# A change to a kernel

A Trainium2 kernel in raw Bass. Each change is traced through the code before it is run; then its result is given, and at the end why.

## The inputs

The reference program's inputs, by name, type and shape:

~~~text
L0_attn_x: float32 [1, 2048, 128]
L0_attn_Wq: float32 [16, 128, 64]
L0_attn_Wk: float32 [16, 128, 64]
L0_attn_Wv: float32 [16, 128, 64]
L0_attn_Wp: float32 [1024, 128]
L0_attn_bp: float32 [128]
L0_attn_rel_table: float32 [33, 16]
L0_ffn_w_gate: float32 [352, 128]
L0_ffn_w_up: float32 [352, 128]
L0_ffn_w_down: float32 [128, 352]
~~~

## The kernel

This version passes the check below. Parts that the changes do not touch are left out, as marked.

~~~python
from contextlib import ExitStack
import concourse.bass as bass
from concourse import mybir
F32 = mybir.dt.float32
F16 = mybir.dt.float16
BF16 = mybir.dt.bfloat16
I32 = mybir.dt.int32
ALU = mybir.AluOpType
ACT = mybir.ActivationFunctionType
AX = mybir.AxisListType
RMAX = bass.bass_isa.ReduceOp.max
P = 128
T = 2048
C = 128
H = 16
D = 64
I = 352
BLOCK = 16
MAX_REL = 16
NT = T // P
NC4 = T // 512
NCH = T // 256
BAND = P + MAX_REL
VW = 2 * D + 2
BIG = 2.0 ** 100
EPS = 1e-5
GROUPS = []
# ... lines 28 to 31 left out
NG = len(GROUPS)
LAST_GROUP = [max(g for g in range(NG) if GROUPS[g][0] == c) for c in range(NCH)]
def group_columns(g):
    _, tiles = GROUPS[g]
    return tiles[-1][1] + tiles[-1][2]
def band_regions(g):
    c, tiles = GROUPS[g]
    out = []
    for j, col, _ in tiles:
        if j == 2 * c:
            out.append((col, BAND, 0))
        if j == 2 * c + 1:
            out.append((col, P, 0))
        if j == 2 * c - 1:
            out.append((col, MAX_REL, P))
    return out
BANDED = [g for g in range(NG) if band_regions(g)]
N_BAND = sum(len(band_regions(g)) for g in range(NG))
def bands_through(g):
    return sum(len(band_regions(x)) for x in range(g + 1))
def max_items():
    pieces = [(i, n) for i in range(NT) for n in range((i + 1) // 4)]
    items = []
    for a, b in zip(pieces[::2], pieces[1::2]):
        items.append(([(a[0], 512 * a[1], 512, 0), (b[0], 512 * b[1], 512, 512)], [4 * a[0] + a[1], 4 * b[0] + b[1]]))
    for tiles, keys, pitch in (((2, 6), 384, 512), ((10, 14), 384, 512), ((1, 5, 9, 13), 256, 256), ((0, 4, 8, 12), 128, 128)):
        items.append(([(i, 512 * ((i + 1) // 4), keys, pitch * n) for n, i in enumerate(tiles)],
                      [4 * i + (i + 1) // 4 for i in tiles]))
    return items
MAX_ITEMS = max_items()
NM = len(MAX_ITEMS)
MAX_SLOT = {}
_n = 0
for _s in range(3, 17):
    for _k in range(2 if _s >= 13 else 1):
        MAX_SLOT.setdefault(_s, []).append(_n)
        _n += 1
assert _n == NM
PROJ_SLOT = {0: [0], 1: [1], 2: [2], 3: [3]}
MB_SLOT = {17: [0], 18: [1], 19: [2, 3]}
M16_SLOT = 16
LAG = 3
POOL_LO = {g for g in range(NG) if g in (2, 4, 6, 9, 12, 14, 17)}
def lows_through(g, pool):
    return sum(1 for x in range(g + 1) if (x in POOL_LO) == pool)
def misc_events(u, heads=10 ** 9):
    h, s = divmod(u, NG)
    prep = h + 1 < heads
    hh, g = divmod(u - LAG - 1, NG)
    tr = [("tr", hh, LAST_GROUP.index(g))] if g in LAST_GROUP and hh % 2 == 1 and hh > 0 else []
    mbs = [("mb", h + 1, c) for c in MB_SLOT.get(s, []) if prep]
    proj = [("proj", h + 1, c) for c in PROJ_SLOT.get(s, []) if prep]
    return (tr + proj) if proj else mbs[:1] + tr + mbs[1:]
def event_before(u, n, heads):
    if n:
        return misc_events(u, heads)[n - 1]
    u -= 1
    while not misc_events(u, heads):
        u -= 1
    return misc_events(u, heads)[-1]
def layer_kernel(nc, x, wq, wk, wv, wp, bp, rel_table, w_gate, w_up, w_down, out):
    band_dram = nc.dram_tensor("band_scratch", (2, H, P * (BAND + 1)), F32, kind="Internal").ap()
    with ExitStack() as ctx:
        def sb(name, shape, dt=F32):
            return ctx.enter_context(nc.sbuf_tensor(name, shape, dt))
        def pb(name, cols):
            return ctx.enter_context(nc.psum_tensor(name, [P, cols], F32))
        def sem(name):
            return ctx.enter_context(nc.semaphore(name))
        st = [pb("scoresT0", 1024), pb("scoresT1", 1024)]
        mx = pb("max_scores", 1024)
        ov = pb("out_acc", 512)
        misc = pb("misc", 512)
# ... lines 105 to 112 left out
        t_hi = sb("qk_hi", [P, T], F16)
        t_lo = sb("qk_lo", [P, T], F16)
        ops = sb("score_operands", [P, 8, T], F16)
        ma = [ops[:, p, :] for p in (0, 1)]
        sa = [ops[:, 2 + p, :] for p in (0, 1)]
        mb = [ops[:, 4 + p, :] for p in (0, 1)]
        sc = [ops[:, 6 + p, :] for p in (0, 1)]
        pr = sb("probs", [P, 4, 1024])
        pp = sb("probs_parts", [P, 8, 1024], F16)
        ph = [pp[:, b, :] for b in range(4)]
        pl = [pp[:, 4 + b, :] for b in range(4)]
        on = sb("out_pair", [P, NT, P])
        mxp = sb("max_parts", [P, NT, 4])
        mxt = sb("max_tiles", [P, NT])
        m16 = sb("max16", [P, NT], F16)
        rden = sb("rden", [P, 2])
        id32 = sb("id32", [P, P])
# ... lines 130 to 152 left out
        e_scale = k8[:, 1:2]
# ... lines 154 to 163 left out
        def ot(pair):
            v = vo[:].rearrange("p (q two) n -> p q (two n)", two=2)
            return v[:, bass.ds(pair, 1), 0:T].rearrange("p q n -> p (q n)")
        x_in, w_in, wv_in, t_in, small_in = sem("x_in"), sem("w_in"), sem("wv_in"), sem("t_in"), sem("small_in")
        consts = sem("consts")
# ... lines 169 to 171 left out
        bmax_ready, bfac_ready = sem("bmax_ready"), sem("bfac_ready")
        v_ready, v_hi, v_lo = sem("v_ready"), sem("v_hi"), sem("v_lo")
        wquant, wt_ready, wt_done = sem("wquant"), sem("wt_ready"), sem("wt_done")
# ... lines 175 to 177 left out
        proj_ready, qk_hi, qk_lo = sem("proj_ready"), sem("qk_hi_done"), sem("qk_lo_done")
        shuf = [sem(f"shuffled{c}") for c in range(NC4)]
        mx_filled, mx_reduced, m16_ready = sem("mx_filled"), sem("mx_reduced"), sem("m16_ready")
        mxt_ready = sem("mxt_ready")
        mb_ready, mb_done = sem("mb_ready"), sem("mb_done")
        st_ready, exp_done, hi_done = sem("st_ready"), sem("exp_done"), sem("hi_done")
        band_done, lo_dve, lo_pool = sem("band_done"), sem("lo_dve"), sem("lo_pool")
        pv_done, rden_ready, norm_done = sem("pv_done"), sem("rden_ready"), sem("norm_done")
        tr_ready, tr_done = sem("tr_ready"), sem("tr_done")
# ... lines 187 to 193 left out
        def at(i, h, per, k):
            return i * (2 * per) + (h * per + k)
        def held(eng, value):
            if not isinstance(value, int):
                eng.compute_val(value)
            return value
        def load_w(sp, i, h):
            p = h % 2
            for n, w in enumerate((wq, wk)):
                src = w[bass.ds(i * 2 + h, 1), :, :].rearrange("o c d -> (o c) d")
                sp.dma_start(wqk[p][:, D * n:D * n + D], src).then_inc(w_loaded[p], 16)
        def shuffle(sp, i, h):
            p = h % 2
            parts = [held(sp, at(i, h, NC4, c + 1)) for c in range(NC4)]
            free = held(sp, at(i, h - 1, NG, 1)) if h else 0
            for c in range(NC4):
                cols = slice(512 * c, 512 * c + 512)
                sp.wait_ge(qk_lo, parts[c])
                if h:
                    sp.wait_ge(st_ready, free)
                for dst, src in ((ma[p][0:D], t_hi[0:D]), (ma[p][D:P], t_hi[0:D]), (sa[p][0:D], t_hi[D:P]),
                                 (sa[p][D:P], t_lo[D:P]), (mb[p][0:D], t_lo[0:D]), (sc[p][0:D], t_hi[D:P])):
                    sp.dma_start(dst[:, cols], src[:, cols]).then_inc(shuf[c], 16)
        def load_v(sp, i, h):
            p = h % 2
            if h >= 1:
                sp.wait_ge(pv_done, at(i, h - 1, NG, 1))
            src = v16[:, bass.ds(i * 2 + h, 1), :, :].rearrange("p o t w -> p (o t w)")
            sp.dma_start(vs[p][:, :], src).then_inc(v_loaded[p], 16)
        def misc_free(pe, i, event):
            kind, h, c = event
            if kind == "proj":
                pe.wait_ge(qk_lo, at(i, h, NC4, c + 1))
            elif kind == "mb":
                pe.wait_ge(mb_done, at(i, h, NC4, c + 1))
            else:
                pe.wait_ge(tr_done, i * NCH + ((h - 1) // 2 * NCH + c + 1))
        def project(pe, i, h, c):
            p = h % 2
            pe.wait_ge(w_loaded[p], i * 32 + (h // 2 + 1) * 32)
            pe.matmul(misc[:, 0:512], wqk[p][:], xt[:, 512 * c:512 * c + 512], start=True, stop=True).then_inc(proj_ready, 1)
        def max_fill(pe, i, h, n):
            p = h % 2
            segs, _ = MAX_ITEMS[n]
            for c in range(max(t for t, _, _, _ in segs) // 4 + 1):
                pe.wait_ge(shuf[c], i * 192 + 96 * (h + 1))
            if h or n:
                pe.wait_ge(mx_reduced, at(i, h, NM, n))
            for t, key, keys, col in segs:
                end = (t + 1) * P
                own = key <= t * P < key + keys
                beside = not own and key <= t * P - MAX_REL < key + keys
                last = pe.matmul(mx[:, col:col + keys], ma[p][:, t * P:t * P + P], sa[p][:, key:key + keys],
                                 start=True, stop=not (own or beside))
                if own:
                    a = max(key, t * P - MAX_REL) if t else 0
                    b0 = a - (t * P - MAX_REL)
                    last = pe.matmul(mx[:, col + a - key:col + end - key], idb[:],
                                     bias_max[:, bass.ds(i * 2 + h, 1), b0:BAND].rearrange("p o n -> p (o n)"),
                                     start=False, stop=True)
                if beside:
                    a = t * P - MAX_REL
                    last = pe.matmul(mx[:, col + a - key:col + keys], idb[:],
                                     bias_max[:, bass.ds(i * 2 + h, 1), 0:MAX_REL].rearrange("p o n -> p (o n)"),
                                     start=False, stop=True)
            last.then_inc(mx_filled, 1)
        def spread_max(pe, i, h, c):
            pe.wait_ge(m16_ready, at(i, h, 1, 1))
            for n in range(4):
                t = 4 * c + n
                last = pe.matmul(misc[:, P * n:P * n + P], m16[:, t:t + 1].to_broadcast([P, P]), id16[:],
                                 start=True, stop=True)
            last.then_inc(mb_ready, 1)
        def scores(pe, i, h, g):
            p, b = h % 2, g % 2
            c, tiles = GROUPS[g]
            if h or g >= 2:
                pe.wait_ge(exp_done, at(i, h, NG, g - 1))
            for n in range(c // 2 + 1):
                pe.wait_ge(shuf[n], i * 192 + 96 * (h + 1))
            pe.wait_ge(mb_done, at(i, h, NC4, c // 2 + 1))
            for j, col, w in tiles:
                q0 = 256 * c + 256 - w
                diagonal = j >= 2 * c
                o = st[b][:, col:col + w]
                keys = slice(j * P, j * P + P)
                pe.matmul(o, sa[p][:, keys], ma[p][:, q0:q0 + w], start=True, stop=False)
                last = pe.matmul(o, sc[p][:, keys], mb[p][:, q0:q0 + w], start=False, stop=not diagonal)
                if diagonal:
                    last = pe.matmul(st[b][:, col:col + P], idb[:], mask_t[:], start=False, stop=True)
            last.then_inc(st_ready, 1)
        def weigh(pe, i, h, g):
            p, b = h % 2, g % 4
            c, tiles = GROUPS[g]
            first = g == 0 or GROUPS[g - 1][0] != c
            if first:
                pe.wait_ge(v_loaded[p], i * 16 + (h // 2 + 1) * 16)
                if h or c:
                    pe.wait_ge(norm_done, at(i, h, NCH, c))
            pe.wait_ge(hi_done, at(i, h, NG, g + 1))
            if g in POOL_LO:
                pe.wait_ge(lo_pool, at(i, h, lows_through(NG - 1, True), lows_through(g, True)))
            else:
                pe.wait_ge(lo_dve, at(i, h, lows_through(NG - 1, False), lows_through(g, False)))
            start = first
            for j, col, w in tiles:
                v_hi1 = vs[p][:, j * VW:j * VW + D + 1]
                v_low = vs[p][:, j * VW + D + 1:j * VW + 2 * D + 1]
                for n in range(w // P):
                    a = n + 2 - w // P
                    o = ov[:, a * (D + 1):a * (D + 1) + D + 1]
                    end = j == 2 * c + a
                    pe.matmul(o, ph[b][:, col + P * n:col + P * n + P], v_hi1, start=start, stop=False,
                              skip_group_check=True)
                    start = False
                    pe.matmul(o, pl[b][:, col + P * n:col + P * n + P], v_hi1, start=False, stop=end,
                              skip_group_check=True)
                    last = pe.matmul(o[:, 0:D], ph[b][:, col + P * n:col + P * n + P], v_low, start=False, stop=end,
                                     skip_group_check=True)
            last.then_inc(pv_done, 1)
        def turn_out(pe, i, h, c):
            pe.wait_ge(norm_done, at(i, h, NCH, c + 1))
            for n in range(2):
                last = pe.transpose(misc[:, P * n:P * n + P], on[:, 2 * c + n, :], id32[:])
            last.then_inc(tr_ready, 1)
        def qk_high(act, i, h, c):
            act.wait_ge(proj_ready, at(i, h, NC4, c + 1))
            if h:
                act.wait_ge(shuf[c], i * 192 + 96 * h)
            act.activation(t_hi[:, 512 * c:512 * c + 512], misc[:, 0:512], ACT.Copy, scale=s_q).then_inc(qk_hi, 1)
        def keep_max(act, i, h, c):
            act.wait_ge(mb_ready, at(i, h, NC4, c + 1))
            if h:
                act.wait_ge(st_ready, at(i, h - 1, NG, 1))
            act.activation(mb[h % 2][D:P, 512 * c:512 * c + 512], misc[D:P, 0:512], ACT.Copy).then_inc(mb_done, 1)
        def keep_out(act, i, h, c):
            act.wait_ge(tr_ready, i * NCH + ((h - 1) // 2 * NCH + c + 1))
            act.activation(ot(i + (h - 1) // 2)[:, 256 * c:256 * c + 256], misc[:, 0:256], ACT.Copy).then_inc(tr_done, 1)
        def exps(act, i, h, g):
            act.wait_ge(st_ready, at(i, h, NG, g + 1))
            if h or g >= 4:
                act.wait_ge(pv_done, at(i, h, NG, g - 3))
            n = group_columns(g)
            act.activation(pr[:, g % 4, 0:n], st[g % 2][:, 0:n], ACT.Exp, scale=e_scale).then_inc(exp_done, 1)
        def prob_high(act, i, h, g):
            act.wait_ge(exp_done, at(i, h, NG, g + 1))
            if g in BANDED:
                act.wait_ge(band_done, at(i, h, N_BAND, bands_through(g)))
            n = group_columns(g)
            act.activation(ph[g % 4][:, 0:n], pr[:, g % 4, 0:n], ACT.Copy).then_inc(hi_done, 1)
        def band(pool, i, h, g):
            if g not in BANDED:
                return
            probs = held(pool, at(i, h, NG, g + 1))
            for col, w, b0 in band_regions(g):
                o = pr[:, g % 4, col:col + w]
                f = bias_factor[:, bass.ds(i * 2 + h, 1), b0:b0 + w].rearrange("p o n -> p (o n)")
                pool.wait_ge(bfac_ready, 1)
                pool.wait_ge(exp_done, probs)
                pool.tensor_tensor(o, o, f, ALU.mult).then_inc(band_done, 1)
        def prob_low(eng, i, h, g, done):
            eng.wait_ge(hi_done, at(i, h, NG, g + 1))
            n = group_columns(g)
            eng.tensor_tensor(pl[g % 4][:, 0:n], pr[:, g % 4, 0:n], ph[g % 4][:, 0:n], ALU.subtract).then_inc(done, 1)
        def qk_low(v, i, h, c):
            v.wait_ge(qk_hi, at(i, h, NC4, c + 1))
            cols = slice(512 * c, 512 * c + 512)
            v.scalar_tensor_tensor(t_lo[:, cols], misc[:, 0:512], s_q, t_hi[:, cols], ALU.mult, ALU.subtract)\
                .then_inc(qk_lo, 1)
        def max_reduce(v, i, h, n):
            segs, outs = MAX_ITEMS[n]
            v.wait_ge(mx_filled, at(i, h, NM, n + 1))
            keys, pitch = segs[0][2], segs[1][3]
            src = mx[:, 0:pitch * len(segs)].rearrange("p (s k) -> p s k", k=pitch)[:, :, 0:keys]
            flat = mxp[:].rearrange("p t n -> p (t n)")
            v.tensor_reduce(flat[:, outs[0]:outs[-1] + 1:outs[1] - outs[0]], src, AX.X, ALU.max).then_inc(mx_reduced, 1)
        def max_combine(v, i, h):
            v.wait_ge(mx_reduced, at(i, h, NM, NM))
            v.tensor_reduce(mxt[:], mxp[:], AX.X, ALU.max).then_inc(mxt_ready, 1)
            v.wait_ge(mxt_ready, at(i, h, 1, 1))
            if h:
                v.wait_ge(mb_ready, at(i, h, NC4, 0))
            v.tensor_scalar(m16[:], mxt[:], 2.0 ** -21, None, ALU.mult).then_inc(m16_ready, 1)
        def normalise(v, i, h, c):
            v.wait_ge(pv_done, at(i, h, NG, LAST_GROUP[c] + 1))
            o = ov[:, 0:2 * (D + 1)].rearrange("p (a d) -> p a d", a=2)
            if h or c:
                v.wait_ge(norm_done, at(i, h, NCH, c))
            v.reciprocal(rden[:].rearrange("p (a o) -> p a o", o=1), o[:, :, D:D + 1]).then_inc(rden_ready, 1)
            v.wait_ge(rden_ready, at(i, h, NCH, c + 1))
            if h >= 2:
                v.wait_ge(tr_ready, i * NCH + ((h - 2) // 2 * NCH + c + 1))
            v.scalar_tensor_tensor(on[:, 2 * c:2 * c + 2, D * (h % 2):D * (h % 2) + D], o[:, :, 0:D], un_v,
                                   rden[:].rearrange("p (a o) -> p a o", o=1).to_broadcast([P, 2, D]),
                                   ALU.mult, ALU.mult).then_inc(norm_done, 1)
        def lagged(u, lag):
            return divmod(u - lag, NG)
        def slot(engine, eng, i, u, begin=0, end=10 ** 9):
            h, s = divmod(u, NG)
            heads = -(-end // NG)
            here = u < end
            prep = here and h + 1 < heads
            old = lambda lag: begin <= u - lag < end
            events = [(n, e) for n, e in enumerate(misc_events(u, heads)) if e[0] != "tr" or old(LAG + 1)]
            items = MAX_SLOT.get(s, []) if prep else []
            if engine == "pe":
                def use_misc(n, e):
                    misc_free(eng, i, event_before(u, n, heads))
                    {"proj": project, "mb": spread_max, "tr": turn_out}[e[0]](eng, i, e[1], e[2])
                if here:
                    scores(eng, i, h, s)
                early = [(n, e) for n, e in events if (e[0], e[2]) != ("mb", 3)]
                for n, e in early:
                    use_misc(n, e)
                for n in items[:1]:
                    max_fill(eng, i, h + 1, n)
                if old(LAG):
                    weigh(eng, i, *lagged(u, LAG))
                for n in items[1:]:
                    max_fill(eng, i, h + 1, n)
                for n, e in events[len(early):]:
                    use_misc(n, e)
            elif engine == "act":
                if here:
                    exps(eng, i, h, s)
                projected = [e for _, e in events if e[0] == "proj"]
                if projected:
                    for _, e in events:
                        if e[0] == "tr":
                            keep_out(eng, i, e[1], e[2])
                for e in projected:
                    qk_high(eng, i, e[1], e[2])
                if old(1):
                    prob_high(eng, i, *lagged(u, 1))
                for _, e in events:
                    if e[0] == "mb":
                        keep_max(eng, i, e[1], e[2])
                    if e[0] == "tr" and not projected:
                        keep_out(eng, i, e[1], e[2])
            elif engine == "pool":
                if here:
                    band(eng, i, h, s)
                if old(1) and (u - 1) % NG in POOL_LO:
                    prob_low(eng, i, *lagged(u, 1), lo_pool)
            elif engine == "dve":
                if prep:
                    for c in PROJ_SLOT.get(s, []):
                        qk_low(eng, i, h + 1, c)
                for n in items[:1]:
                    max_reduce(eng, i, h + 1, n)
                if old(2) and (u - 2) % NG not in POOL_LO:
                    prob_low(eng, i, *lagged(u, 2), lo_dve)
# ... lines 446 to 449 left out
                for n in items[1:]:
                    max_reduce(eng, i, h + 1, n)
                if prep and s == M16_SLOT:
                    max_combine(eng, i, h + 1)
        def steps(engine, eng):
            for u in range(LAG + 1):
                slot(engine, eng, 0, u)
            with eng.Fori(0, H // 2 - 1) as i:
                for u in range(LAG + 1, LAG + 1 + 2 * NG):
                    slot(engine, eng, i, u)
            for u in range(LAG + 1, 2 * NG + LAG + 1):
                slot(engine, eng, H // 2 - 1, u, begin=0, end=2 * NG)
        def fp4(v, src, dst, a, b, n, link):
            nb = n // BLOCK
            blocks = lambda t: t[:, 0:n].rearrange("p (b e) -> p b e", e=BLOCK)
            wide = lambda t: t[:, 0:nb].rearrange("p (b o) -> p b o", o=1).to_broadcast([P, nb, BLOCK])
            link(v.tensor_reduce(amax[:, 0:nb], blocks(src), AX.X, ALU.max, apply_absolute_value=True))
            link(v.tensor_scalar(qscale[:, 0:nb], amax[:, 0:nb], 1.0 / 6.0, 1e-12, ALU.mult, ALU.max))
            link(v.reciprocal(amax[:, 0:nb], qscale[:, 0:nb]))
            link(v.tensor_scalar(qinv[:, 0:nb], amax[:, 0:nb], 1.0 - 2.0 ** -22, None, ALU.mult))
            link(v.tensor_tensor(blocks(a), blocks(src), wide(qinv), ALU.mult))
            link(v.tensor_scalar(b[:, 0:n].bitcast(I32), a[:, 0:n].bitcast(I32), 0x7F800000, None, ALU.bitwise_and))
            link(v.tensor_scalar(b[:, 0:n], b[:, 0:n], 1.0, 1.5 * 2.0 ** 22, ALU.max, ALU.mult))
            link(v.tensor_tensor(a[:, 0:n], a[:, 0:n], b[:, 0:n], ALU.add))
            link(v.tensor_tensor(a[:, 0:n], a[:, 0:n], b[:, 0:n], ALU.subtract))
            return lambda: v.tensor_tensor(blocks(dst), blocks(a), wide(qscale), ALU.mult)
# ... lines 476 to 478 left out
        def _(sp):
# ... lines 480 to 497 left out
            sp.dma_start(pf[:, 0:H * BAND].rearrange("p (h c) -> p h c", h=H),
                         tiles[1].rearrange("h p c -> p h c")).then_inc(band_in, 16)
            shuffle(sp, 0, 0)
            sp.wait_ge(v_lo, 2 * NT)
            load_v(sp, 0, 0)
            with sp.Fori(0, H // 2 - 1) as i:
                for h in (1, 2):
                    shuffle(sp, i, h)
                    load_v(sp, i, h)
                    sp.wait_ge(proj_ready, at(i, h, NC4, 0))
                    load_w(sp, i, h + 1)
            shuffle(sp, H // 2 - 1, 1)
            load_v(sp, H // 2 - 1, 1)
# ... lines 511 to 556 left out
        CONSTS_1 = 18
        @block.scalar
        def _(act):
# ... lines 560 to 582 left out
            for n in range(4):
                act.wait_ge(wt_ready, min(n, 2) + 1)
                src, dst = ((st[0][:, 0:I], wgu[:, 0:I]), (st[1][:, 0:I], wgu[:, I:2 * I]),
                            (mx[:, 0:2 * C], wd[:, 0:2, :].rearrange("p k c -> p (k c)")),
                            (mx[0:rest, 2 * C:3 * C], wd[0:rest, 2, :]))[n]
                act.activation(dst, src, ACT.Copy).then_inc(wt_done, 1)
            for c in range(NC4):
                qk_high(act, 0, 0, c)
            for c in range(NC4):
                if c == 0:
                    act.wait_ge(v_ready, 2 * NT)
                keep_max(act, 0, 0, c)
# ... lines 595 to 614 left out
        def _(pe):
# ... lines 616 to 647 left out
            for c in range(NC4):
                if c:
                    misc_free(pe, 0, ("proj", 0, c - 1))
                project(pe, 0, 0, c)
            pe.wait_ge(wt_done, 4)
            pe.wait_ge(bmax_ready, 1)
            pe.wait_ge(consts, CONSTS_1 + 2)
            for n in range(NM):
                max_fill(pe, 0, 0, n)
            for c in range(NC4):
                misc_free(pe, 0, ("mb", 0, c - 1) if c else ("proj", 0, NC4 - 1))
                spread_max(pe, 0, 0, c)
            steps("pe", pe)
            pe.wait_ge(exp_done, H * NG)
            pe.wait_ge(tr_done, H // 2 * NCH)
            pe.wait_ge(norm_done, H * NCH)
            with pe.Fori(0, NC4) as q:
                for k in range(H // 2):
# ... lines 666 to 700 left out
        def _(v):
            n_links = [0]
            def link(ins):
                n_links[0] += 1
                ins.then_inc(dve, 1)
                v.wait_ge(dve, n_links[0])
# ... lines 707 to 761 left out
            for n in range(NM):
                max_reduce(v, 0, 0, n)
            max_combine(v, 0, 0)
            steps("dve", v)
            v.wait_ge(tr_done, H // 2 * NCH)
            v.wait_ge(pv_done, H * NG)
            base = n_links[0]
            def ln_stats(q, k, tlink):
                for t in range(4):
                    tlink(v.bn_stats(bn[:, t, :], res[:, C * t:C * t + C]))
                v.memset(rstd[:], 0.0).then_inc(rstd_free, 1)
                for t in range(4):
                    v.bn_aggr(mv[:, t, :], bn[:, t, :]).then_inc(mv_rd, 1)
                v.wait_ge(mv_rd, q * 8 + 4 * k)
                v.wait_ge(rstd_free, q * 2 + k)
                tlink(v.tensor_copy(rstd[:], mv[:, :, 0]))
                tlink(v.tensor_scalar(mv[:, :, 1], mv[:, :, 1], EPS, None, ALU.add))
                tlink(v.reciprocal(mv[:, :, 0], mv[:, :, 1]))
                tlink(v.tensor_copy(mv[:, :, 1], rstd[:]))
                v.sem_inc(var_rd, 1)
                v.wait_ge(std_rd, q * 2 + k)
            def ln_apply(dst, tlink):
                for t in range(4):
                    tlink(v.tensor_scalar(dst[:, C * t:C * t + C], res[:, C * t:C * t + C], mv[:, t, 1:2],
                                          rstd[:, t:t + 1], ALU.subtract, ALU.mult))
            TAIL_LINKS = 2 * (8 + 4) + 2 + 2 * FP4_LINKS
            with v.Fori(0, NC4) as q:
                count = [0]
                def tlink(ins):
                    count[0] += 1
                    ins.then_inc(dve, 1)
                    v.wait_ge(dve, q * TAIL_LINKS + (base + count[0]))
# ... lines 794 to 816 left out
_INS = ['L0_attn_x', 'L0_attn_Wq', 'L0_attn_Wk', 'L0_attn_Wv', 'L0_attn_Wp', 'L0_attn_bp', 'L0_attn_rel_table',
        'L0_ffn_w_gate', 'L0_ffn_w_up', 'L0_ffn_w_down']
_OUTS = [((1, T, C), 'float32')]
def kernel(**inputs):
# ... lines 821 to 826 left out
    for name in _INS:
        a = _np.ascontiguousarray(inputs[name])
        arrays[f"in_{name}_dram"] = a
        args.append(nc.dram_tensor(f"in_{name}_dram", a.shape, _mybir.dt.from_np(a.dtype), kind="ExternalInput").ap())
    for i, (shape, dtype) in enumerate(_OUTS):
        dt = _mybir.dt.from_np(_np.dtype(dtype))
        args.append(nc.dram_tensor(f"out_{i}_dram", shape, dt, kind="ExternalOutput").ap())
# ... lines 834 to 838 left out
~~~

## The check

Each version is built for the chip and then run in the instruction-level simulator with its race detector on. The run must end, and the outputs must be finite and agree with the reference within bounds. A version can fail by a data race, a semaphore race, a deadlock, NaN or inf, wrong values, a read of memory that it has not written, or a refusal by the build. The simulator fills memory that was never written with NaN and refuses most reads of bytes that still belong to an earlier tile.

## Change 1, to the kernel above

~~~diff
--- before.py
+++ after.py
@@ -49,46 +49,48 @@
 N_BAND = sum(len(band_regions(g)) for g in range(NG))
 def bands_through(g):
     return sum(len(band_regions(x)) for x in range(g + 1))
-def max_items():
-    pieces = [(i, n) for i in range(NT) for n in range((i + 1) // 4)]
+def max_items(tiles):
+    pieces = [(i, n) for i in tiles for n in range((i + 1) // 4)]
     items = []
     for a, b in zip(pieces[::2], pieces[1::2]):
         items.append(([(a[0], 512 * a[1], 512, 0), (b[0], 512 * b[1], 512, 512)], [4 * a[0] + a[1], 4 * b[0] + b[1]]))
-    for tiles, keys, pitch in (((2, 6), 384, 512), ((10, 14), 384, 512), ((1, 5, 9, 13), 256, 256), ((0, 4, 8, 12), 128, 128)):
-        items.append(([(i, 512 * ((i + 1) // 4), keys, pitch * n) for n, i in enumerate(tiles)],
-                      [4 * i + (i + 1) // 4 for i in tiles]))
+    for keys, pitch in ((384, 512), (256, 256), (128, 128)):
+        pair = [i for i in tiles if (i + 1) % 4 == keys // P]
+        items.append(([(i, 512 * ((i + 1) // 4), keys, pitch * n) for n, i in enumerate(pair)],
+                      [4 * i + (i + 1) // 4 for i in pair]))
     return items
-MAX_ITEMS = max_items()
+NM0 = len(max_items(range(NT // 2)))
+MAX_ITEMS = max_items(range(NT // 2)) + max_items(range(NT // 2, NT))
 NM = len(MAX_ITEMS)
-MAX_SLOT = {}
-_n = 0
-for _s in range(3, 17):
-    for _k in range(2 if _s >= 13 else 1):
-        MAX_SLOT.setdefault(_s, []).append(_n)
-        _n += 1
-assert _n == NM
-PROJ_SLOT = {0: [0], 1: [1], 2: [2], 3: [3]}
-MB_SLOT = {17: [0], 18: [1], 19: [2, 3]}
-M16_SLOT = 16
-LAG = 3
-POOL_LO = {g for g in range(NG) if g in (2, 4, 6, 9, 12, 14, 17)}
-def lows_through(g, pool):
-    return sum(1 for x in range(g + 1) if (x in POOL_LO) == pool)
-def misc_events(u, heads=10 ** 9):
+assert NM == NG
+HI_LAG, LO_LAG, LAG = 2, 3, 4
+NR = 5
+MAX_AT = 2
+PEEL = 6
+PRE_ITEMS = NM - MAX_AT
+POOL_LO = {g for g in range(NG) if g in (1, 3, 5, 7, 9, 11, 13, 15, 16, 17, 19)}
+DVE_HI = {g for g in range(NG) if g in (2, 4, 8, 12, 14, 16, 18)}
+def through(g, kind):
+    return sum(1 for x in range(g + 1) if x in kind)
+ACT_HI = {g for g in range(NG) if g not in DVE_HI}
+DVE_LO = {g for g in range(NG) if g not in POOL_LO}
+BANK_USES = {1: ("proj", 1, 3), 3: ("mb", 0, 2), 5: ("mb", 0, 3), 9: ("mb", 1, 0), 11: ("mb", 1, 1),
+             14: ("proj", 2, 0), 17: ("proj", 2, 1), 19: ("proj", 2, 2)}
+ODD_USES = {7: ("tr", 0, 0), 12: ("tr", 0, 1), 16: ("tr", 0, 2)}
+EVEN_USES = {4: ("tr", -1, 3)}
+FIRST_USES = [("proj", 0, c) for c in range(NC4)] + [("mb", 0, 0), ("mb", 0, 1)] + [("proj", 1, c) for c in range(3)]
+def bank_use(u, heads=10 ** 9):
     h, s = divmod(u, NG)
-    prep = h + 1 < heads
-    hh, g = divmod(u - LAG - 1, NG)
-    tr = [("tr", hh, LAST_GROUP.index(g))] if g in LAST_GROUP and hh % 2 == 1 and hh > 0 else []
-    mbs = [("mb", h + 1, c) for c in MB_SLOT.get(s, []) if prep]
-    proj = [("proj", h + 1, c) for c in PROJ_SLOT.get(s, []) if prep]
-    return (tr + proj) if proj else mbs[:1] + tr + mbs[1:]
-def event_before(u, n, heads):
-    if n:
-        return misc_events(u, heads)[n - 1]
+    kind, dh, c = {**BANK_USES, **(ODD_USES if h % 2 else EVEN_USES)}.get(s, (None, 0, 0))
+    hh = h + dh
+    if kind is None or hh < 0 or hh >= heads:
+        return None
+    return kind, hh, c
+def use_before(u, heads):
     u -= 1
-    while not misc_events(u, heads):
+    while u >= 0 and not bank_use(u, heads):
         u -= 1
-    return misc_events(u, heads)[-1]
+    return bank_use(u, heads) if u >= 0 else FIRST_USES[-1]
 def layer_kernel(nc, x, wq, wk, wv, wp, bp, rel_table, w_gate, w_up, w_down, out):
     band_dram = nc.dram_tensor("band_scratch", (2, H, P * (BAND + 1)), F32, kind="Internal").ap()
     with ExitStack() as ctx:
@@ -117,7 +119,7 @@
         sa = [ops[:, 2 + p, :] for p in (0, 1)]
         mb = [ops[:, 4 + p, :] for p in (0, 1)]
         sc = [ops[:, 6 + p, :] for p in (0, 1)]
-        pr = sb("probs", [P, 4, 1024])
+        pr = sb("probs", [P, NR, 1024])
         pp = sb("probs_parts", [P, 8, 1024], F16)
         ph = [pp[:, b, :] for b in range(4)]
         pl = [pp[:, 4 + b, :] for b in range(4)]
@@ -176,11 +178,11 @@
         w_loaded = [sem("w_loaded0"), sem("w_loaded1")]
         v_loaded = [sem("v_loaded0"), sem("v_loaded1")]
         proj_ready, qk_hi, qk_lo = sem("proj_ready"), sem("qk_hi_done"), sem("qk_lo_done")
-        shuf = [sem(f"shuffled{c}") for c in range(NC4)]
+        shuf = [sem(f"shuffled{c}") for c in range(2)]
         mx_filled, mx_reduced, m16_ready = sem("mx_filled"), sem("mx_reduced"), sem("m16_ready")
         mxt_ready = sem("mxt_ready")
         mb_ready, mb_done = sem("mb_ready"), sem("mb_done")
-        st_ready, exp_done, hi_done = sem("st_ready"), sem("exp_done"), sem("hi_done")
+        st_ready, exp_done, hi_act, hi_dve = sem("st_ready"), sem("exp_done"), sem("hi_act"), sem("hi_dve")
         band_done, lo_dve, lo_pool = sem("band_done"), sem("lo_dve"), sem("lo_pool")
         pv_done, rden_ready, norm_done = sem("pv_done"), sem("rden_ready"), sem("norm_done")
         tr_ready, tr_done = sem("tr_ready"), sem("tr_done")
@@ -202,24 +204,33 @@
             for n, w in enumerate((wq, wk)):
                 src = w[bass.ds(i * 2 + h, 1), :, :].rearrange("o c d -> (o c) d")
                 sp.dma_start(wqk[p][:, D * n:D * n + D], src).then_inc(w_loaded[p], 16)
-        def shuffle(sp, i, h):
+        def shuffle(sp, i, h, half):
             p = h % 2
-            parts = [held(sp, at(i, h, NC4, c + 1)) for c in range(NC4)]
-            free = held(sp, at(i, h - 1, NG, 1)) if h else 0
-            for c in range(NC4):
-                cols = slice(512 * c, 512 * c + 512)
-                sp.wait_ge(qk_lo, parts[c])
-                if h:
-                    sp.wait_ge(st_ready, free)
-                for dst, src in ((ma[p][0:D], t_hi[0:D]), (ma[p][D:P], t_hi[0:D]), (sa[p][0:D], t_hi[D:P]),
-                                 (sa[p][D:P], t_lo[D:P]), (mb[p][0:D], t_lo[0:D]), (sc[p][0:D], t_hi[D:P])):
-                    sp.dma_start(dst[:, cols], src[:, cols]).then_inc(shuf[c], 16)
+            parts = held(sp, at(i, h, NC4, 2 * half + 2))
+            free = held(sp, at(i, h - 1, NG, 0)) if h >= 2 else 0
+            cols = slice(1024 * half, 1024 * half + 1024)
+            sp.wait_ge(qk_lo, parts)
+            if h >= 2:
+                sp.wait_ge(st_ready, free)
+            both = ops[0:D, 2 + p:8:4, cols]
+            sp.dma_start(both, t_hi[D:P, cols].rearrange("p (o n) -> p o n", o=1).to_broadcast([D, 2, 1024]))\
+                .then_inc(shuf[half], 16)
+            for dst, src in ((ma[p][0:D], t_hi[0:D]), (ma[p][D:P], t_hi[0:D]), (sa[p][D:P], t_lo[D:P]),
+                             (mb[p][0:D], t_lo[0:D])):
+                sp.dma_start(dst[:, cols], src[:, cols]).then_inc(shuf[half], 16)
         def load_v(sp, i, h):
             p = h % 2
-            if h >= 1:
-                sp.wait_ge(pv_done, at(i, h - 1, NG, 1))
+            if h >= 2:
+                sp.wait_ge(pv_done, at(i, h - 1, NG, 0))
             src = v16[:, bass.ds(i * 2 + h, 1), :, :].rearrange("p o t w -> p (o t w)")
             sp.dma_start(vs[p][:, :], src).then_inc(v_loaded[p], 16)
+        def fetch(sp, i, h, more=True):
+            shuffle(sp, i, h, 0)
+            if more:
+                sp.wait_ge(proj_ready, at(i, h - 1, NC4, NC4))
+                load_w(sp, i, h + 1)
+            shuffle(sp, i, h, 1)
+            load_v(sp, i, h)
         def misc_free(pe, i, event):
             kind, h, c = event
             if kind == "proj":
@@ -227,7 +238,7 @@
             elif kind == "mb":
                 pe.wait_ge(mb_done, at(i, h, NC4, c + 1))
             else:
-                pe.wait_ge(tr_done, i * NCH + ((h - 1) // 2 * NCH + c + 1))
+                pe.wait_ge(tr_done, i * NC4 + ((h - 1) // 2 * NC4 + c + 1))
         def project(pe, i, h, c):
             p = h % 2
             pe.wait_ge(w_loaded[p], i * 32 + (h // 2 + 1) * 32)
@@ -235,8 +246,7 @@
         def max_fill(pe, i, h, n):
             p = h % 2
             segs, _ = MAX_ITEMS[n]
-            for c in range(max(t for t, _, _, _ in segs) // 4 + 1):
-                pe.wait_ge(shuf[c], i * 192 + 96 * (h + 1))
+            pe.wait_ge(shuf[0 if n < NM0 else 1], i * 160 + 80 * (h + 1))
             if h or n:
                 pe.wait_ge(mx_reduced, at(i, h, NM, n))
             for t, key, keys, col in segs:
@@ -258,7 +268,7 @@
                                      start=False, stop=True)
             last.then_inc(mx_filled, 1)
         def spread_max(pe, i, h, c):
-            pe.wait_ge(m16_ready, at(i, h, 1, 1))
+            pe.wait_ge(m16_ready, at(i, h, 2, c // 2 + 1))
             for n in range(4):
                 t = 4 * c + n
                 last = pe.matmul(misc[:, P * n:P * n + P], m16[:, t:t + 1].to_broadcast([P, P]), id16[:],
@@ -269,8 +279,6 @@
             c, tiles = GROUPS[g]
             if h or g >= 2:
                 pe.wait_ge(exp_done, at(i, h, NG, g - 1))
-            for n in range(c // 2 + 1):
-                pe.wait_ge(shuf[n], i * 192 + 96 * (h + 1))
             pe.wait_ge(mb_done, at(i, h, NC4, c // 2 + 1))
             for j, col, w in tiles:
                 q0 = 256 * c + 256 - w
@@ -290,11 +298,8 @@
                 pe.wait_ge(v_loaded[p], i * 16 + (h // 2 + 1) * 16)
                 if h or c:
                     pe.wait_ge(norm_done, at(i, h, NCH, c))
-            pe.wait_ge(hi_done, at(i, h, NG, g + 1))
-            if g in POOL_LO:
-                pe.wait_ge(lo_pool, at(i, h, lows_through(NG - 1, True), lows_through(g, True)))
-            else:
-                pe.wait_ge(lo_dve, at(i, h, lows_through(NG - 1, False), lows_through(g, False)))
+            kind, done = (POOL_LO, lo_pool) if g in POOL_LO else (DVE_LO, lo_dve)
+            pe.wait_ge(done, at(i, h, len(kind), through(g, kind)))
             start = first
             for j, col, w in tiles:
                 v_hi1 = vs[p][:, j * VW:j * VW + D + 1]
@@ -312,14 +317,14 @@
                                      skip_group_check=True)
             last.then_inc(pv_done, 1)
         def turn_out(pe, i, h, c):
-            pe.wait_ge(norm_done, at(i, h, NCH, c + 1))
-            for n in range(2):
-                last = pe.transpose(misc[:, P * n:P * n + P], on[:, 2 * c + n, :], id32[:])
+            pe.wait_ge(norm_done, at(i, h, NCH, 2 * c + 2))
+            for n in range(4):
+                last = pe.transpose(misc[:, P * n:P * n + P], on[:, 4 * c + n, :], id32[:])
             last.then_inc(tr_ready, 1)
         def qk_high(act, i, h, c):
             act.wait_ge(proj_ready, at(i, h, NC4, c + 1))
             if h:
-                act.wait_ge(shuf[c], i * 192 + 96 * h)
+                act.wait_ge(shuf[c // 2], i * 160 + 80 * h)
             act.activation(t_hi[:, 512 * c:512 * c + 512], misc[:, 0:512], ACT.Copy, scale=s_q).then_inc(qk_hi, 1)
         def keep_max(act, i, h, c):
             act.wait_ge(mb_ready, at(i, h, NC4, c + 1))
@@ -327,34 +332,40 @@
                 act.wait_ge(st_ready, at(i, h - 1, NG, 1))
             act.activation(mb[h % 2][D:P, 512 * c:512 * c + 512], misc[D:P, 0:512], ACT.Copy).then_inc(mb_done, 1)
         def keep_out(act, i, h, c):
-            act.wait_ge(tr_ready, i * NCH + ((h - 1) // 2 * NCH + c + 1))
-            act.activation(ot(i + (h - 1) // 2)[:, 256 * c:256 * c + 256], misc[:, 0:256], ACT.Copy).then_inc(tr_done, 1)
+            act.wait_ge(tr_ready, i * NC4 + ((h - 1) // 2 * NC4 + c + 1))
+            act.activation(ot(i + (h - 1) // 2)[:, 512 * c:512 * c + 512], misc[:, 0:512], ACT.Copy).then_inc(tr_done, 1)
         def exps(act, i, h, g):
             act.wait_ge(st_ready, at(i, h, NG, g + 1))
+            if h or g >= NR:
+                act.wait_ge(pv_done, at(i, h, NG, g - NR + 1))
+            n = group_columns(g)
+            act.activation(pr[:, g % NR, 0:n], st[g % 2][:, 0:n], ACT.Exp, scale=e_scale).then_inc(exp_done, 1)
+        def prob_high(eng, i, h, g):
+            eng.wait_ge(exp_done, at(i, h, NG, g + 1))
             if h or g >= 4:
-                act.wait_ge(pv_done, at(i, h, NG, g - 3))
+                eng.wait_ge(pv_done, at(i, h, NG, g - 3))
+            if g in BANDED:
+                eng.wait_ge(band_done, at(i, h, N_BAND, bands_through(g)))
             n = group_columns(g)
-            act.activation(pr[:, g % 4, 0:n], st[g % 2][:, 0:n], ACT.Exp, scale=e_scale).then_inc(exp_done, 1)
-        def prob_high(act, i, h, g):
-            act.wait_ge(exp_done, at(i, h, NG, g + 1))
-            if g in BANDED:
-                act.wait_ge(band_done, at(i, h, N_BAND, bands_through(g)))
-            n = group_columns(g)
-            act.activation(ph[g % 4][:, 0:n], pr[:, g % 4, 0:n], ACT.Copy).then_inc(hi_done, 1)
+            if g in DVE_HI:
+                eng.tensor_copy(ph[g % 4][:, 0:n], pr[:, g % NR, 0:n]).then_inc(hi_dve, 1)
+            else:
+                eng.activation(ph[g % 4][:, 0:n], pr[:, g % NR, 0:n], ACT.Copy).then_inc(hi_act, 1)
         def band(pool, i, h, g):
             if g not in BANDED:
                 return
             probs = held(pool, at(i, h, NG, g + 1))
             for col, w, b0 in band_regions(g):
-                o = pr[:, g % 4, col:col + w]
+                o = pr[:, g % NR, col:col + w]
                 f = bias_factor[:, bass.ds(i * 2 + h, 1), b0:b0 + w].rearrange("p o n -> p (o n)")
                 pool.wait_ge(bfac_ready, 1)
                 pool.wait_ge(exp_done, probs)
                 pool.tensor_tensor(o, o, f, ALU.mult).then_inc(band_done, 1)
         def prob_low(eng, i, h, g, done):
-            eng.wait_ge(hi_done, at(i, h, NG, g + 1))
+            kind, hi = (DVE_HI, hi_dve) if g in DVE_HI else (ACT_HI, hi_act)
+            eng.wait_ge(hi, at(i, h, len(kind), through(g, kind)))
             n = group_columns(g)
-            eng.tensor_tensor(pl[g % 4][:, 0:n], pr[:, g % 4, 0:n], ph[g % 4][:, 0:n], ALU.subtract).then_inc(done, 1)
+            eng.tensor_tensor(pl[g % 4][:, 0:n], pr[:, g % NR, 0:n], ph[g % 4][:, 0:n], ALU.subtract).then_inc(done, 1)
         def qk_low(v, i, h, c):
             v.wait_ge(qk_hi, at(i, h, NC4, c + 1))
             cols = slice(512 * c, 512 * c + 512)
@@ -367,13 +378,14 @@
             src = mx[:, 0:pitch * len(segs)].rearrange("p (s k) -> p s k", k=pitch)[:, :, 0:keys]
             flat = mxp[:].rearrange("p t n -> p (t n)")
             v.tensor_reduce(flat[:, outs[0]:outs[-1] + 1:outs[1] - outs[0]], src, AX.X, ALU.max).then_inc(mx_reduced, 1)
-        def max_combine(v, i, h):
-            v.wait_ge(mx_reduced, at(i, h, NM, NM))
-            v.tensor_reduce(mxt[:], mxp[:], AX.X, ALU.max).then_inc(mxt_ready, 1)
-            v.wait_ge(mxt_ready, at(i, h, 1, 1))
+        def max_combine(v, i, h, half):
+            rows = slice(NT // 2 * half, NT // 2 * half + NT // 2)
+            v.wait_ge(mx_reduced, at(i, h, NM, NM if half else NM0))
+            v.tensor_reduce(mxt[:, rows], mxp[:, rows, :], AX.X, ALU.max).then_inc(mxt_ready, 1)
+            v.wait_ge(mxt_ready, at(i, h, 2, half + 1))
             if h:
-                v.wait_ge(mb_ready, at(i, h, NC4, 0))
-            v.tensor_scalar(m16[:], mxt[:], 2.0 ** -21, None, ALU.mult).then_inc(m16_ready, 1)
+                v.wait_ge(mb_ready, at(i, h - 1, NC4, 2 * half + 2))
+            v.tensor_scalar(m16[:, rows], mxt[:, rows], 2.0 ** -21, None, ALU.mult).then_inc(m16_ready, 1)
         def normalise(v, i, h, c):
             v.wait_ge(pv_done, at(i, h, NG, LAST_GROUP[c] + 1))
             o = ov[:, 0:2 * (D + 1)].rearrange("p (a d) -> p a d", a=2)
@@ -382,7 +394,7 @@
             v.reciprocal(rden[:].rearrange("p (a o) -> p a o", o=1), o[:, :, D:D + 1]).then_inc(rden_ready, 1)
             v.wait_ge(rden_ready, at(i, h, NCH, c + 1))
             if h >= 2:
-                v.wait_ge(tr_ready, i * NCH + ((h - 2) // 2 * NCH + c + 1))
+                v.wait_ge(tr_ready, i * NC4 + ((h - 2) // 2 * NC4 + c // 2 + 1))
             v.scalar_tensor_tensor(on[:, 2 * c:2 * c + 2, D * (h % 2):D * (h % 2) + D], o[:, :, 0:D], un_v,
                                    rden[:].rearrange("p (a o) -> p a o", o=1).to_broadcast([P, 2, D]),
                                    ALU.mult, ALU.mult).then_inc(norm_done, 1)
@@ -390,74 +402,57 @@
             return divmod(u - lag, NG)
         def slot(engine, eng, i, u, begin=0, end=10 ** 9):
             h, s = divmod(u, NG)
-            heads = -(-end // NG)
+            heads = end // NG
             here = u < end
-            prep = here and h + 1 < heads
             old = lambda lag: begin <= u - lag < end
-            events = [(n, e) for n, e in enumerate(misc_events(u, heads)) if e[0] != "tr" or old(LAG + 1)]
-            items = MAX_SLOT.get(s, []) if prep else []
+            use = bank_use(u, heads)
+            item = (s - MAX_AT) % NM
+            hm = h if s < MAX_AT else h + 1
+            has_item = hm < heads
             if engine == "pe":
-                def use_misc(n, e):
-                    misc_free(eng, i, event_before(u, n, heads))
-                    {"proj": project, "mb": spread_max, "tr": turn_out}[e[0]](eng, i, e[1], e[2])
                 if here:
                     scores(eng, i, h, s)
-                early = [(n, e) for n, e in events if (e[0], e[2]) != ("mb", 3)]
-                for n, e in early:
-                    use_misc(n, e)
-                for n in items[:1]:
-                    max_fill(eng, i, h + 1, n)
+                if use:
+                    misc_free(eng, i, use_before(u, heads))
+                    {"proj": project, "mb": spread_max, "tr": turn_out}[use[0]](eng, i, use[1], use[2])
+                if has_item:
+                    max_fill(eng, i, hm, item)
                 if old(LAG):
                     weigh(eng, i, *lagged(u, LAG))
-                for n in items[1:]:
-                    max_fill(eng, i, h + 1, n)
-                for n, e in events[len(early):]:
-                    use_misc(n, e)
             elif engine == "act":
                 if here:
                     exps(eng, i, h, s)
-                projected = [e for _, e in events if e[0] == "proj"]
-                if projected:
-                    for _, e in events:
-                        if e[0] == "tr":
-                            keep_out(eng, i, e[1], e[2])
-                for e in projected:
-                    qk_high(eng, i, e[1], e[2])
-                if old(1):
-                    prob_high(eng, i, *lagged(u, 1))
-                for _, e in events:
-                    if e[0] == "mb":
-                        keep_max(eng, i, e[1], e[2])
-                    if e[0] == "tr" and not projected:
-                        keep_out(eng, i, e[1], e[2])
+                if use:
+                    {"proj": qk_high, "mb": keep_max, "tr": keep_out}[use[0]](eng, i, use[1], use[2])
+                if old(HI_LAG) and (u - HI_LAG) % NG in ACT_HI:
+                    prob_high(eng, i, *lagged(u, HI_LAG))
             elif engine == "pool":
                 if here:
                     band(eng, i, h, s)
-                if old(1) and (u - 1) % NG in POOL_LO:
-                    prob_low(eng, i, *lagged(u, 1), lo_pool)
+                if old(LO_LAG) and (u - LO_LAG) % NG in POOL_LO:
+                    prob_low(eng, i, *lagged(u, LO_LAG), lo_pool)
             elif engine == "dve":
-                if prep:
-                    for c in PROJ_SLOT.get(s, []):
-                        qk_low(eng, i, h + 1, c)
-                for n in items[:1]:
-                    max_reduce(eng, i, h + 1, n)
-                if old(2) and (u - 2) % NG not in POOL_LO:
-                    prob_low(eng, i, *lagged(u, 2), lo_dve)
+                if use and use[0] == "proj":
+                    qk_low(eng, i, use[1], use[2])
+                if has_item:
+                    max_reduce(eng, i, hm, item)
+                if old(HI_LAG) and (u - HI_LAG) % NG in DVE_HI:
+                    prob_high(eng, i, *lagged(u, HI_LAG))
+                if old(LO_LAG) and (u - LO_LAG) % NG in DVE_LO:
+                    prob_low(eng, i, *lagged(u, LO_LAG), lo_dve)
                 if old(LAG):
                     hh, g = lagged(u, LAG)
                     if g in LAST_GROUP:
                         normalise(eng, i, hh, LAST_GROUP.index(g))
-                for n in items[1:]:
-                    max_reduce(eng, i, h + 1, n)
-                if prep and s == M16_SLOT:
-                    max_combine(eng, i, h + 1)
+                if has_item and item in (NM0 - 1, NM - 1):
+                    max_combine(eng, i, hm, item // (NM - 1))
         def steps(engine, eng):
-            for u in range(LAG + 1):
+            for u in range(PEEL):
                 slot(engine, eng, 0, u)
             with eng.Fori(0, H // 2 - 1) as i:
-                for u in range(LAG + 1, LAG + 1 + 2 * NG):
+                for u in range(PEEL, PEEL + 2 * NG):
                     slot(engine, eng, i, u)
-            for u in range(LAG + 1, 2 * NG + LAG + 1):
+            for u in range(PEEL, 2 * NG + LAG + 1):
                 slot(engine, eng, H // 2 - 1, u, begin=0, end=2 * NG)
         def fp4(v, src, dst, a, b, n, link):
             nb = n // BLOCK
@@ -497,17 +492,16 @@
             sp.dma_start(bias_factor[:], tiles[0].rearrange("h p c -> p h c")).then_inc(band_in, 16)
             sp.dma_start(pf[:, 0:H * BAND].rearrange("p (h c) -> p h c", h=H),
                          tiles[1].rearrange("h p c -> p h c")).then_inc(band_in, 16)
-            shuffle(sp, 0, 0)
+            shuffle(sp, 0, 0, 0)
+            shuffle(sp, 0, 0, 1)
             sp.wait_ge(v_lo, 2 * NT)
             load_v(sp, 0, 0)
-            with sp.Fori(0, H // 2 - 1) as i:
-                for h in (1, 2):
-                    shuffle(sp, i, h)
-                    load_v(sp, i, h)
-                    sp.wait_ge(proj_ready, at(i, h, NC4, 0))
-                    load_w(sp, i, h + 1)
-            shuffle(sp, H // 2 - 1, 1)
-            load_v(sp, H // 2 - 1, 1)
+            fetch(sp, 0, 1)
+            with sp.Fori(0, H // 2 - 2) as i:
+                fetch(sp, i, 2)
+                fetch(sp, i, 3)
+            fetch(sp, H // 2 - 2, 2)
+            fetch(sp, H // 2 - 2, 3, more=False)
             o = out[0].rearrange("(q t p) c -> q p t c", p=P, t=4)
             sp.sem_inc(out_sem, 16)
             with sp.Fori(0, NC4) as q:
@@ -586,12 +580,9 @@
                             (mx[:, 0:2 * C], wd[:, 0:2, :].rearrange("p k c -> p (k c)")),
                             (mx[0:rest, 2 * C:3 * C], wd[0:rest, 2, :]))[n]
                 act.activation(dst, src, ACT.Copy).then_inc(wt_done, 1)
-            for c in range(NC4):
-                qk_high(act, 0, 0, c)
-            for c in range(NC4):
-                if c == 0:
-                    act.wait_ge(v_ready, 2 * NT)
-                keep_max(act, 0, 0, c)
+            act.wait_ge(v_ready, 2 * NT)
+            for kind, h, c in FIRST_USES:
+                {"proj": qk_high, "mb": keep_max}[kind](act, 0, h, c)
             steps("act", act)
             with act.Fori(0, NC4) as q:
                 act.wait_ge(y_ps, q + 1)
@@ -645,21 +636,21 @@
                         last = pe.transpose(mx[0:w, P * t:P * t + P], hq[:, 6 * C + P * t:6 * C + P * t + w], id32[:])
                 last.then_inc(wt_ready, 1)
             pe.wait_ge(band_row, 1)
-            for c in range(NC4):
-                if c:
-                    misc_free(pe, 0, ("proj", 0, c - 1))
-                project(pe, 0, 0, c)
-            pe.wait_ge(wt_done, 4)
-            pe.wait_ge(bmax_ready, 1)
-            pe.wait_ge(consts, CONSTS_1 + 2)
-            for n in range(NM):
-                max_fill(pe, 0, 0, n)
-            for c in range(NC4):
-                misc_free(pe, 0, ("mb", 0, c - 1) if c else ("proj", 0, NC4 - 1))
-                spread_max(pe, 0, 0, c)
+            for n, (kind, h, c) in enumerate(FIRST_USES):
+                if n == NC4:
+                    pe.wait_ge(wt_done, 4)
+                    pe.wait_ge(bmax_ready, 1)
+                    pe.wait_ge(consts, CONSTS_1 + 2)
+                    for item in range(NM0):
+                        max_fill(pe, 0, 0, item)
+                if n:
+                    misc_free(pe, 0, FIRST_USES[n - 1])
+                {"proj": project, "mb": spread_max}[kind](pe, 0, h, c)
+            for item in range(NM0, PRE_ITEMS):
+                max_fill(pe, 0, 0, item)
             steps("pe", pe)
             pe.wait_ge(exp_done, H * NG)
-            pe.wait_ge(tr_done, H // 2 * NCH)
+            pe.wait_ge(tr_done, H // 2 * NC4)
             pe.wait_ge(norm_done, H * NCH)
             with pe.Fori(0, NC4) as q:
                 for k in range(H // 2):
@@ -759,11 +750,15 @@
             v.wait_ge(wquant, 1)
             for c in range(NC4):
                 qk_low(v, 0, 0, c)
-            for n in range(NM):
-                max_reduce(v, 0, 0, n)
-            max_combine(v, 0, 0)
+            for item in range(NM0):
+                max_reduce(v, 0, 0, item)
+            max_combine(v, 0, 0, 0)
+            for c in range(3):
+                qk_low(v, 0, 1, c)
+            for item in range(NM0, PRE_ITEMS):
+                max_reduce(v, 0, 0, item)
             steps("dve", v)
-            v.wait_ge(tr_done, H // 2 * NCH)
+            v.wait_ge(tr_done, H // 2 * NC4)
             v.wait_ge(pv_done, H * NG)
             base = n_links[0]
             def ln_stats(q, k, tlink):
~~~

### Trace

1. The diff in order.
- `max_items(tiles)` is split by half. `MAX_ITEMS` and `LAG` are redefined; `NM0`, the other lags, `PEEL` and `NR` are new, with tables of `misc` uses.
- `pr` has 5 slots. `shuf` has 2 semaphores; `hi_done` becomes `hi_act`/`hi_dve`.
- `shuffle` works by half with 5 DMAs. `load_v` waits for less; `fetch` is new.
- `max_fill`, `spread_max` and `max_combine` work by half. `scores` loses its `shuf` waits.
- `weigh` loses its `hi_done` wait. `turn_out`/`keep_out` move 512 columns.
- `exps`, `prob_high` and `prob_low` get new slots, engines and counts.
- `slot`, `steps`, the SP loop and the preludes of ACT, PE and DVE are rewritten.

2. Counts. The `GROUPS` lines are left out; `group_columns` and the 1024-column buffers fit 1+1+2+2+3+3+4+4 = 20 groups, and the old tables reach slot 19. Tiles 0..7 give pieces 3:1, 4:1, 5:1, 6:1, 7:2 = 6, so 3 pairs plus 3 tails: `NM0` = 6. Tiles 8..15 give 22 pieces: 11+3 = 14. `NM` = 20 = `NG`, so the assert holds. The tails (2,6), (1,5), (0,4) and (10,14), (9,13), (8,12) cover the old lists. Each item has two segments, so `pitch*2` is at most 1024 and the output slice has two elements.

3. Operand of the merged DMA: `ops[0:D, 2 + p:8:4, cols]` takes 2,6 for p=0 and 3,7 for p=1, which are `sa[p]` and `sc[p]`. The source repeats `t_hi[D:P]`, and the Trainium skill says a DMA source may repeat. Five DMAs of 16 make 80 per head, matching `i * 160 + 80 * (h + 1)`.

4. Do `scores` read operands that no wait covers? `max_fill` for items 0..5 waits `shuf[0]` and the others wait `shuf[1]`. Head h's items 0..17 stand on PE in slots 2..19 of head h-1, or in the prelude. Both sems have thus been waited for at this head's value before slot 0, on the same engine. `sc` and `mb` are inside the same 80. Covered.

5. Can `shuffle` overwrite operands still read? Head h uses parity p, last used by h-2. `free = at(i, h - 1, NG, 0)` = 20(h-1) counts all scores through head h-2; its max items 18 and 19 run in slots 0 and 1 of h-2, earlier on PE. Head 1 has no free wait, but its first shuffle needs `qk_lo` of projections issued after PE waited `bmax_ready` and `consts`. `load_v` likewise waits all of head h-2. `load_w(h+1)` waits `proj_ready` through head h-1, the last reader of that parity.

6. `t_hi`: `qk_high` for chunk c waits `shuf[c // 2]` at 80h, so the previous head's half copy has landed. `t_lo` follows `qk_hi`. The next shuffle on that sem needs the new `qk_lo`, so the counts of two heads cannot mix.

7. `if h` inside the loop, where h=0 means any even head. The loop runs u=6..45. At u=6, `prob_high` has g=4 (waits, g>=4), `exps` g=6 (waits, g>=5), `weigh` g=2 (c=2, waits). Max items there have hm=1; `keep_max` uses at h=0 have hh=1. `normalise` skips `tr_ready` for h=0, c>=2. Could that overwrite `on` before the previous pair's transposes? The last one, ("tr",-1,3), is on PE at u=44, before the weigh at u=46 and later whose `pv_done` normalise awaits; the skill states that MATMULs complete in program order. c=0 and 1 at u=44, 45 wait `tr_ready` i*4+1. Closed.

8. `misc` order: `FIRST_USES` ends with proj(1,2). u=1 is proj(1,3), 3 mb(0,2), 5 mb(0,3), 9 and 11 mb(1,0..1), 14, 17, 19 proj(2,0..2), 21 proj(2,3), 23 mb(1,2), 25 mb(1,3), 27 tr c0, 32 tr c1, 34 proj(3,0), 36 tr c2, 37, 39, 41 proj(3,1..3), 43 mb(2,2), 44 tr c3, 45 mb(2,3). `use_before(1)` returns `FIRST_USES[-1]`; at u=9 it returns mb(0,3), which after shifting i is u=45's use. Each wait names the consumer of the true predecessor. In the epilogue heads=2, uses for heads 2 and 3 vanish, and u=44 is inside `range(6, 45)`. Four tr per pair give 32 = `H // 2 * NC4`.

9. `pr`, `ph`, `pl`. `exps(g)` overwrites group g-5 after `pv_done` g-4, which counts g-5. That weigh waited for `lo`, which waited for `hi`, which waited for `exp_done` and `band_done`; all readers are covered. `prob_high` waits `pv_done` g-3, so `ph[g % 4]` is free; `prob_low` inherits this through `hi_act`/`hi_dve`. The same chain closes `weigh`'s dropped `hi` wait. Each sem has one incrementing engine, with sizes 13 and 7, counted by `through`. For g=2, high and low are both on DVE, and `hi_dve` is waited between them. 20 divides by 5, 4 and 2, so slots agree across heads.

10. Max halves. `max_combine` half 0 follows item 5 (slot 7), half 1 item 19 (slot 1). `m16` rows are rewritten after `mb_ready` at(i,h-1,4,2) or 4, issued at slot 11 or 5 earlier. `mxp` rows 8..15 are next written at slot 8, after half 1 was combined at slot 1. Spread for c=2 at slot 3 waits value 2 of the head. The prelude does items 0..17; u=0 and 1 do 18 and 19.

11. Deadlock. PE slot u weighs u-4, needing `lo` from slot u-1, itself needing `hi` from slot u-2 and band from slot u-4. DVE normalise at slot 35 needs PE slot 35; tr c2 is PE slot 36. tr c3 at 44 needs normalise at 43. `max_fill` at slot 2 needs a shuffle requiring `qk_lo` from slot 17 of the previous head and `st_ready` of its slot 19. `mb_done` 3 is needed at g=6, issued at slot 3; 4 at g=12, issued at slot 5. No edge points forward.

12. SP: fetch head 1, then 2..13 over six trips, then 14 and 15; `load_w` reaches 15, and only the last omits it. ACT now waits `v_ready` earlier; the producer lines are left out, but the visible end of the PE prelude from the weight transposes on has no v matmul, so they stand earlier on PE.

13. Space: `pr` grows 4 KiB; the total cannot be formed. Its possible aliases are in left-out lines and show no clash. fp32 to fp16 `tensor_copy` is legal on DVE; Pool touches only SBUF.

14. No fault is found. The riskiest new access is `scores` reading the shuffled operands without its own wait; `pe.wait_ge(shuf[0 if n < NM0 else 1], ...)`, earlier on the same queue, closes it. The forecast is a pass, with residual risk in unseen aliases.

Verdict before the run: it passes the check (chance of passing: 80 in 100).

### Result

The version passed the check.

## Why change 1 passed

A near version failed with a data race:

~~~text
RaceCondition: Single-core race (core 0)
WRITE(probs_parts) without proper synchronization with prior op READ(probs_parts) which is PE instruction #10337, but this WRITE is only synchronized with PE instructions through #10330.
Prior Instruction I-5007 :  PE Matmult out=[dt.float32@out_acc_set:[[512, 128], [1, 64]]] in=[dt.float16@v_head1_set+65:[[2080, 128], [1, 64]], dt.float16@probs_parts_set:[[8192, 128], [1, 128]]] start_tensor_calc=False stop_tensor_calc=False tile_size=(128, 128) tile_position=(0, 0) 
[cut]
~~~

From that version to this one:

~~~diff
--- before.py
+++ after.py
@@ -343,4 +343,6 @@
         def prob_high(eng, i, h, g):
             eng.wait_ge(exp_done, at(i, h, NG, g + 1))
+            if h or g >= 4:
+                eng.wait_ge(pv_done, at(i, h, NG, g - 3))
             if g in BANDED:
                 eng.wait_ge(band_done, at(i, h, N_BAND, bands_through(g)))
~~~

The easiest break is the fourfold reuse of `ph`. `probs` now has `NR = 5` slots, so `exps(g)` waits only for `pv_done` at `g - NR + 1`, which is g-4 and covers `weigh` of groups 0 to g-5. `ph[g % 4]` was last read by `weigh` of group g-4. `prob_high` therefore needs its own `eng.wait_ge(pv_done, at(i, h, NG, g - 3))`, whose count g-3 includes that group. It stands before both the ACT and the DVE form, and `prob_low` inherits it through `hi_act` or `hi_dve`, so `pl` is safe too. In the kernel before the change `exps` itself waited for `g - 3`, and `prob_high` followed through `exp_done`.

The near version lacks exactly those two lines. Its message names a WRITE of `probs_parts` ordered only through PE #10330, while matmul #10337 still reads it. That matmul has 64 output columns and reads `v_head1` at +65, so it is the `v_low` matmul of `weigh` on `ph[0]`. The message cuts off the writer; it is likely `prob_high` of the group four later. The deciding rule comes from the code (five slots against four), and the message confirms it.

On a chip. No chip run of this version is shown, and a pass in the simulator leaves that open.

The trace in hindsight. The forecast was right. Step 9 decided it: it counted both waits, g-4 for `pr` and g-3 for `ph`, the very line the near version lacks. Step 14 named `scores` as the riskiest access instead.

Step 8 is false in its list: "27 tr c0, 32 tr c1" skips u=29, mb(2,0), and u=31, mb(2,1), which `BANK_USES` gives at slots 9 and 11 of head 1. `use_before(32)` thus returns mb(2,1), and the ordering still holds.

Step 12 on `v_ready`, step 13 on space and aliases, and step 2's group sizes rested on left-out lines. The pass settles the build's space doubt and, in the simulator, the alias doubt.

To carry over. When one ring of a pipeline gets more slots than the rings fed from it, count anew, for each ring, the semaphore value that frees its slot; a wait relaxed for the longer ring may no longer protect the shorter one.
